# A change to a kernel

A Trainium2 kernel in raw Bass. Each change is traced through the code before it is run; then its result is given, and at the end why.

## The inputs

From the reference program:

~~~python
kernel_name = 'mk_flamingo_gated_d4_seqx_r8_579d6e'
~~~

The reference program's inputs, by name, type and shape:

~~~text
x: float32 [4, 256, 128]
ctx_1024: float32 [4, 64, 128]
mask_Bx1x1xS2_ff0: float32 [4, 1, 1, 64]
mask_SxS_bc0: bool [256, 256]
g_xattn: float32 [4]
g_ffn: float32 [4]
L0_xattn_query_kernel: float32 [16, 128, 64]
L0_xattn_key_kernel: float32 [16, 128, 64]
L0_xattn_value_kernel: float32 [16, 128, 64]
L0_xattn_projection_kernel: float32 [16, 64, 128]
L0_xattn_projection_bias: float32 [128]
L0_ffn_W1: float32 [512, 128]
L0_ffn_b1: float32 [512]
L0_ffn_W2: float32 [128, 512]
L0_ffn_b2: float32 [128]
L0_ffn_scale: float32 []
L1_xattn_WQ: float32 [128, 1024]
L1_xattn_bQ: float32 [1024]
L1_xattn_WK: float32 [128, 1024]
L1_xattn_bK: float32 [1024]
L1_xattn_WV: float32 [128, 1024]
L1_xattn_bV: float32 [1024]
L1_xattn_WO: float32 [1024, 128]
L1_xattn_bO: float32 [128]
L1_ffn_expert_tokens: float32 [8, 128]
L1_ffn_W1: float32 [8, 128, 512]
L1_ffn_b1: float32 [8, 512]
L1_ffn_W2: float32 [8, 512, 512]
L1_ffn_b2: float32 [8, 512]
L1_ffn_W3: float32 [8, 512, 128]
L1_ffn_b3: float32 [8, 128]
L2_xattn_Wq: float32 [128, 128]
L2_xattn_bq: float32 [128]
L2_xattn_Wk: float32 [128, 128]
L2_xattn_bk: float32 [128]
L2_xattn_Wv: float32 [128, 128]
L2_xattn_bv: float32 [128]
L2_ffn_gate_w: float32 [8, 128]
L2_ffn_gate_up_proj: float32 [8, 1024, 128]
L2_ffn_down_proj: float32 [8, 128, 512]
L3_xattn_Wq: float32 [128, 128]
L3_xattn_Wk: float32 [128, 128]
L3_xattn_Wv: float32 [128, 128]
L3_xattn_hist_W: float32 [128, 256]
L3_xattn_hist_b: float32 [256]
L3_xattn_hist_ln_g: float32 [256]
L3_xattn_hist_ln_b: float32 [256]
L3_xattn_ctx_W1: float32 [256, 64]
L3_xattn_ctx_b1: float32 [64]
L3_xattn_ctx_W2: float32 [64, 1]
L3_xattn_ctx_b2: float32 [1]
L3_xattn_kg_W1: float32 [256, 128]
L3_xattn_kg_b1: float32 [128]
L3_xattn_kg_ln_g: float32 [128]
L3_xattn_kg_ln_b: float32 [128]
L3_xattn_kg_W2: float32 [128, 144]
L3_xattn_kg_b2: float32 [144]
L3_xattn_proj_W: float32 [128, 128]
L3_xattn_proj_b: float32 [128]
L3_ffn_router_w: float32 [8, 128]
L3_ffn_gate_w: float32 [8, 128, 256]
L3_ffn_up_w: float32 [8, 128, 256]
L3_ffn_down_w: float32 [8, 256, 128]
~~~

## The kernel

This version passes the check below. Parts that the changes do not touch are left out, as marked.

~~~python
import numpy as np
import concourse.bass as bass
from concourse import mybir
from contextlib import ExitStack, nullcontext
F32 = mybir.dt.float32
BF16 = mybir.dt.bfloat16
I32 = mybir.dt.int32
U32 = mybir.dt.uint32
U8 = mybir.dt.uint8
ALU = mybir.AluOpType
ACT = mybir.ActivationFunctionType
AX = mybir.AxisListType.X
P = 128
B, S, D = 4, 256, 128
T = B * S
NT = T // P
C = 64
EPS = 1e-5
def idle_matmuls(pe, keep, bank, times):
    for _ in range(times):
        pe.matmul(bank[:, 0:P], keep.identity[:], keep.iota[:], start=True, stop=True)
def clear_banks(pe, keep, banks):
    pe.wait_ge(keep.zero_made, 1)
    for bank in banks:
# ... lines 25 to 28 left out
    for engine in (block.sync, block.scalar, block.vector, block.tensor):
# ... lines 30 to 32 left out
        self.sem, self.n, self.top, self.mark = sem, 0, None, 0
    def add(self, instruction, by=1):
# ... lines 35 to 59 left out
class Scope:
# ... lines 61 to 87 left out
    def psum(self, name, shape, dtype=F32):
        return self.memory.enter_context(self.nc.psum_tensor(f"{self.name}_{name}", shape, dtype))
# ... lines 90 to 98 left out
def entry_tables(nc, keep, bank):
    with Scope(nc, "tables") as s:
        zeroed, identity_made = s.sem("zeroed"), s.sem("identity_made")
        with s.block() as block:
            @block.gpsimd
            def _(pool):
                pool.iota(keep.iota[:], pattern=[[1, P]], base=0, channel_multiplier=0,
                          allow_small_or_imprecise_dtypes=True)
                pool.iota(keep.iota_tiles[:], pattern=[[P, TILES]], base=0, channel_multiplier=0,
                          allow_small_or_imprecise_dtypes=True)
                pool.iota(keep.row[:], pattern=[[1, CHOSEN], [CHOSEN, NT]], base=FIRST_ROW, channel_multiplier=CHOSEN * NT,
                          allow_small_or_imprecise_dtypes=True)
                pool.iota(keep.spare[:], pattern=[[P, TILES]], base=SPARE, channel_multiplier=1,
                          allow_small_or_imprecise_dtypes=True)
                pool.memset(keep.identity[:], 0.0).then_inc(zeroed, 1)
# ... lines 114 to 116 left out
                pool.affine_select(out=keep.identity[:], in_=keep.identity[:], compare_op=ALU.not_equal, fill=1.0,
                                   base=0, pattern=[[-1, P]], channel_multiplier=1).then_inc(identity_made, 1)
            @block.tensor
            def _(pe):
                pe.wait_ge(identity_made, 1)
                idle_matmuls(pe, keep, bank, 7)
# ... lines 123 to 144 left out
        self.keep = keep
# ... lines 146 to 207 left out
        self.keep, self.w, self.scale, self.scores_rhs, self.values_rhs = keep, w, scale, scores_rhs, values_rhs
# ... lines 209 to 223 left out
        w, cols, before = self.w, slice(p * P, (p + 1) * P), self.kv_before[p]
# ... lines 225 to 361 left out
def latent_attention(nc, keep, name, scores_rhs, values_rhs, score_bias, rows, query, query_scale, alone, load_ahead, tables_ahead,
                     table_gate, route_of):
    heads, pairs, width, ring = 16, 8, 18, 3
    with Scope(nc, name) as s:
# ... lines 366 to 372 left out
        ps_scores = s.psum("ps_scores", [P, 2, heads, C])
        ps_turned = s.psum("ps_turned", [P, 2, 4, P])
        ps_out, ps_more = s.psum("ps_out", [P, 512]), s.psum("ps_more", [P, 512])
        parts = [slice(0, 2), slice(2, 4), slice(4, 8)]
        part_of = [0, 0, 1, 1, 2, 2, 2, 2]
        turned = [ps_turned[:, n].rearrange("p c k -> p (c k)") for n in range(2)]
        xn_banks, q_banks = [turned[0], turned[1], ps_more], [ps_out, turned[0], turned[1]]
# ... lines 380 to 382 left out
        sem = {n: s.sem(n) for n in names}
# ... lines 384 to 387 left out
        route = route_of(s, [v[:].rearrange("p t k -> p (t k)") for v in (xn_t, xn, q_t)],
                         (free[0], ps_more), (free[1], free[2]), *turned)
        def x_done(t):
            return sem["x_done"], t + 1
        with s.block() as block:
# ... lines 393 to 419 left out
            def _(pe):
                def turn_xn(n):
                    tiles = range(NT)[parts[n]]
                    pe.wait_ge(sem["xn_ready"], tiles[-1] + 1)
                    for c, t in enumerate(tiles):
                        mm = pe.transpose(xn_banks[n][:, c * P:(c + 1) * P], xn[:, t, :], keep.identity[:])
# ... lines 426 to 443 left out
                def turn_probs(t):
                    pe.wait_ge(sem["exp_done"], (alone + 1) * (t + 1))
                    for half in range(2):
# ... lines 447 to 450 left out
                        for p in range(4 * half, 4 * half + 4):
                            mm = pe.transpose(ps_turned[:, half, p % 4, :],
                                              e[:, t % ring, 2 * p:2 * p + 2, :].rearrange("p h k -> p (h k)"),
                                              keep.identity[:])
# ... lines 455 to 474 left out
                def turn_back(t):
# ... lines 476 to 480 left out
                    for n in range(2):
                        mm = pe.transpose(back[:, n * P:(n + 1) * P], out_t[:, t % 2, n, :], keep.identity[:])
# ... lines 483 to 520 left out
                idle_matmuls(pe, keep, route.idle, 3)
# ... lines 522 to 638 left out
def wide_attention(nc, keep, name, shared, ps, ops, gate, norm, e, alone, load_ahead, next_heads=None, lora_read=None,
                   route_of=None):
    heads, pairs, ring = 16, 8, 3
    with Scope(nc, name) as s:
# ... lines 643 to 652 left out
        sem = {n: s.sem(n) for n in names}
# ... lines 654 to 656 left out
        with s.block() as block:
# ... lines 658 to 680 left out
            def _(pe):
# ... lines 682 to 695 left out
                def turn_probs(t):
                    pe.wait_ge(sem["probs_ready"], t + 1)
                    for half in range(2):
# ... lines 699 to 702 left out
                        for p in range(4 * half, 4 * half + 4):
                            mm = pe.transpose(ps_turned[:, half, p % 4, :],
                                              e[:, t % ring, 2 * p:2 * p + 2, :].rearrange("p h k -> p (h k)"),
                                              keep.identity[:])
# ... lines 707 to 755 left out
                if route:
# ... lines 757 to 764 left out
                    idle_matmuls(pe, keep, route.idle, 3)
# ... lines 766 to 885 left out
RING = 8
class Routes:
    def __init__(self, nc, s, name, placed, placed_in_earlier=(), weighed=True):
# ... lines 889 to 892 left out
        self.scatters_after = [self.scatters_before[u] + scatters(placed, u) for u in range(RING)]
        self.scattered_by = [self.scatters_before[j % RING] + scatters(placed, j % RING, j) for j in range(TILES)]
        self.placed, self.late, self.weighed = placed, len(placed), weighed
        self.slot_weight = s.sb(f"{name}_slot_weight", [P, NT, 2]) if weighed else None
# ... lines 897 to 899 left out
        self.tokens = nc.dram_tensor(f"{name}_tokens", [T, D + 2 if weighed else D], F32, kind="Internal").ap()
# ... lines 901 to 921 left out
class RouteTables:
    def __init__(self, nc, s):
        self.before, self.ones = s.sb("before", [P, P], BF16), s.sb("ones", [P, P], BF16)
# ... lines 925 to 928 left out
    def gpsimd(self, pool, keep):
        pool.memset(self.ones[:], 1.0).then_inc(self.set, 1)
        pool.memset(self.lower[:], 1.0).then_inc(self.set, 1)
        pool.tensor_scalar(self.place[:], keep.iota[:], CENTRE, None, ALU.add).then_inc(self.made, 1)
# ... lines 933 to 941 left out
class Route:
    groups = ((0, 4), (4, 6), (6, 8))
    units = ((0, 3), (3, 5), (5, 6), (6, 7), (7, 8))
    def __init__(self, s, nc, keep, routes, router_t, gate, weighted, regions, turned, scored, counts, order):
        self.keep, self.routes, self.router_t, self.gate, self.weighted = keep, routes, router_t, gate, weighted
        self.turned, self.scored, self.counts, self.order, self.idle = turned, scored, counts, order, turned[0]
# ... lines 948 to 972 left out
        self.sem = {n: s.sem("route_" + n) for n in names}
        self.steps = Tally(self.sem["steps"])
        self.router_at = scored[0][:, 0:EXPERTS]
    def prepare(self, pool):
        made = self.sem["prepared"]
        pool.tensor_scalar(self.centring, self.keep.identity[:], -1.0 / P, None, ALU.add).then_inc(made, 1)
# ... lines 979 to 991 left out
    def turn(self, pe, n, ready):
# ... lines 993 to 995 left out
        for t in range(first, end):
            pe.wait_ge(*ready(t))
            mm = pe.transpose(self.turned[n % 2][:, (t - first) * P:(t - first + 1) * P], self.keep.x[:, t, :], self.keep.identity[:])
        mm.then_inc(self.sem["x_turned"], 1)
    def keep_turned(self, act, n):
        first, end = self.units[n]
        act.wait_ge(self.sem["x_turned"], n + 1)
        act.activation(self.xt[:, first:end, :].rearrange("p t k -> p (t k)"), self.turned[n % 2][:, 0:(end - first) * P], ACT.Copy)            .then_inc(self.sem["x_kept"], 1)
# ... lines 1004 to 1023 left out
    def choose(self, dve, g):
# ... lines 1025 to 1035 left out
        steps.add(dve.tensor_tensor(self.chosen[:, :, of, :],
                                    self.keep.iota[:, None, None, 0:EXPERTS].to_broadcast([P, CHOSEN, end - first, EXPERTS]),
# ... lines 1038 to 1060 left out
    def sync(self, sp):
        routes, sem = self.routes, self.sem
# ... lines 1063 to 1071 left out
        if routes.weighed:
# ... lines 1073 to 1079 left out
        sem, weight = self.sem, self.routes.weight
# ... lines 1081 to 1126 left out
    def list_rows(self, pe, idle):
        idle_matmuls(pe, self.keep, self.idle, idle)
# ... lines 1129 to 1134 left out
    def number(self, dve):
        keep, routes, steps, tables = self.keep, self.routes, self.steps, self.keep.route_tables
# ... lines 1137 to 1153 left out
        slots = self.slot_f.rearrange("p k t -> p (k t)")[:, :, None].to_broadcast([P, n, 8])
        then(dve.tensor_scalar(self.start, slots, ROUNDING, ROUNDING, ALU.add, ALU.subtract))
        then(dve.tensor_tensor(self.within, slots, self.start, ALU.subtract))
# ... lines 1157 to 1171 left out
        then(dve.tensor_tensor(self.past, keep.iota[:, 0:TILES, None].to_broadcast([P, TILES, EXPERTS - 1]),
# ... lines 1173 to 1185 left out
def move_tiles(pool, keep, sem, routes, slots, results, lag, beside=None):
    def scatter(j):
        u = j % RING
        pool.wait_ge(sem["result_kept"], j + 1)
        pool.indirect_dma_start(routes.results, bass.IndirectOffsetOnAxis(ap=routes.row_of[:, j:j + 1], axis=0),
                                results[:, u, :], None).then_inc(keep.scattered[u], 16)
    scattered = [j for j in range(TILES) if j not in routes.placed]
    for j in range(TILES):
        u = j % RING
        if j >= RING:
            pool.wait_ge(sem["weighed" if routes.weighed else "turned"], j - RING + 1)
            if routes.weighed:
                pool.wait_ge(sem["turned"], j - RING + 1)
            pool.wait_ge(keep.gathered[u], routes.gathers_before[u] + 16 * (j // RING))
        pool.indirect_dma_start(slots[:, u, :], None, routes.tokens,
# ... lines 1201 to 1213 left out
def wait_result_free(engine, keep, sem, routes, j):
    if j < RING:
        return
    if j - RING in routes.placed:
        engine.wait_ge(sem["placed"], routes.placed.index(j - RING) + 1)
    else:
        engine.wait_ge(keep.scattered[j % RING], routes.scattered_by[j])
def gelu_experts(nc, keep, name, routes, w, b1, b2, conv_weights, taps, load_ahead, next_operands, combine):
# ... lines 1222 to 1224 left out
    with Scope(nc, name) as s:
        slots, slots_t = s.sb("slots", [P, RING, D]), s.sb("slots_t", [P, 2, P])
# ... lines 1227 to 1229 left out
        ps = s.psum("ps", [P, 6, 512])
# ... lines 1231 to 1234 left out
        late_tiles = list(routes.placed)
        row_of, second = s.sb("row_of", [P, late]), s.sb("second", [P, late])
        second_i, onehot = s.sb("second_i", [P, late], U32), s.sb("onehot", [P, late, NT, P])
        distance = s.sb("distance", [P, late, NT])
        ps_x, ps_y = ps[:, 0], ps[:, 1]
        ps_1, ps_2 = [ps[:, 2], ps[:, 3]], [ps[:, 4], ps[:, 5]]
        names = ["turned", "slots_kept", "own1_kept", "own2_kept", "hidden1_made", "act1_done", "hidden2_made", "act2_done",
                 "result_made", "result_kept", "slot_steps", "onehot_made"]
        sem = {n: s.sem(n) for n in names}
        with s.block() as block:
            @block.gpsimd
            def _(pool):
# ... lines 1247 to 1249 left out
                move_tiles(pool, keep, sem, routes, slots, results, 8, beside)
            block.sync(load_ahead)
            @block.tensor
            def _(pe):
                def turn_slots(j, u, round, first=False):
                    pe.wait_ge(keep.gathered[u], 16 * (round + 1) + routes.gathers_before[u])
                    if not first:
                        pe.wait_ge(sem["slots_kept"], j)
                    pe.transpose(ps_x[:, 0:P], slots[:, u, :], keep.identity[:]).then_inc(sem["turned"], 1)
                def layer1(j, u, first=False):
                    pe.wait_ge(sem["slots_kept"], j + 1)
# ... lines 1261 to 1263 left out
                    for c in range(chunks):
                        mm = pe.matmul(ps_1[u][:, c * P:(c + 1) * P], own1[:, u, c, :], slots_t[:, u, :],
# ... lines 1266 to 1277 left out
                def layer3(j, u, e, first=False):
                    pe.wait_ge(sem["act2_done"], chunks * (j + 1))
                    if not first:
                        pe.wait_ge(sem["result_kept"], j)
                    for c in range(chunks):
                        mm = pe.matmul(ps_y[:, 0:D], act2[:, u, c, :],
                                       w3[:, bass.ds(e, 1), c, :].rearrange("d a h -> d (a h)"),
                                       start=(c == 0), stop=(c == chunks - 1))
                    mm.then_inc(sem["result_made"], 1)
                idle_matmuls(pe, keep, ps_y, 14)
# ... lines 1288 to 1314 left out
                for n, late_tile in enumerate(late_tiles):
                    pe.wait_ge(sem["onehot_made"], n + 1)
                    pe.wait_ge(sem["result_kept"], late_tile + 1)
                    for t in range(NT):
                        mm = pe.matmul(combine.late[t // 4][:, (t % 4) * D:(t % 4 + 1) * D], onehot[:, n, t, :],
# ... lines 1320 to 1323 left out
                idle_matmuls(pe, keep, ps_x, 18)
            @block.scalar
            def _(act):
# ... lines 1327 to 1336 left out
                def gelu2(j, u, first=False):
                    gelu(j, u, sem["hidden2_made"], sem["result_made"], ps_2, act2, b2, sem["act2_done"], first)
# ... lines 1339 to 1350 left out
            def _(dve):
                def own_weights(j, u, first=False):
                    e = expert_index(dve, routes, j)
                    if not first:
                        dve.wait_ge(sem["hidden1_made"], j - 1)
                    dve.tensor_copy(own1[:, u], w1[:, bass.ds(e, 1), :].rearrange("d a (c h) -> d (a c) h", h=P))\
                        .then_inc(sem["own1_kept"], 1)
                    if not first:
                        dve.wait_ge(sem["hidden2_made"], j - 1)
                    dve.tensor_copy(own2[:, u], w2[:, bass.ds(e, 1), :, :].rearrange("d a c h -> d (a c) h"))\
                        .then_inc(sem["own2_kept"], 1)
                def keep_slots(j, u, first=False):
                    dve.wait_ge(sem["turned"], j + 1)
                    if not first:
                        dve.wait_ge(sem["hidden1_made"], j - 1)
                    dve.tensor_copy(slots_t[:, u, :], ps_x[:, 0:P]).then_inc(sem["slots_kept"], 1)
                def keep_result(j, u):
                    e = expert_index(dve, routes, j)
                    dve.wait_ge(sem["result_made"], j + 1)
                    wait_result_free(dve, keep, sem, routes, j)
                    dve.tensor_tensor(results[:, u, :], ps_y[:, 0:D],
                                      b3[:, bass.ds(e, 1), :].rearrange("p a d -> p (a d)"), ALU.add)\
                        .then_inc(sem["result_kept"], 1)
                steps = Tally(sem["slot_steps"])
                def late_distances():
                    first = late_tiles[0]
                    steps.add(dve.tensor_copy(row_of[:], routes.row_of[:, first:TILES]))
                    steps.add(dve.tensor_scalar(second_i[:], routes.row_of[:, first:TILES], 1, None, ALU.bitwise_and))
                    steps.wait(dve)
                    steps.add(dve.tensor_copy(second[:], second_i[:]))
                    steps.wait(dve)
                    steps.add(dve.tensor_tensor(second[:], row_of[:], second[:], ALU.add))
                    steps.wait(dve)
                    steps.add(dve.tensor_scalar(row_of[:], second[:], 0.5 / NT, -1.0 / NT, ALU.mult, ALU.add))
                    steps.wait(dve)
                    for n in range(late):
                        steps.add(dve.tensor_scalar(distance[:, n, :], keep.iota_tiles[:, 0:NT], -1.0 / (NT * P),
                                                    row_of[:, n:n + 1], ALU.mult, ALU.add))
                    steps.wait(dve)
                def mark(n):
                    dve.tensor_tensor(onehot[:, n], keep.iota[:, None, :].to_broadcast([P, NT, P]),
                                      distance[:, n, :, None].to_broadcast([P, NT, P]), ALU.is_equal)\
                        .then_inc(sem["onehot_made"], 1)
                dve.wait_ge(w.loaded, 80)
                own_weights(0, 0, True)
                keep_slots(0, 0, True)
                own_weights(1, 1, True)
                keep_slots(1, 1, True)
                keep_slots(2, 0)
                for j in range(1, TILES - 2):
                    own_weights(j + 1, (j + 1) % 2)
                    keep_slots(j + 2, j % 2)
                    if j >= 2:
                        keep_result(j - 2, (j - 2) % RING)
                    kernels.vector(dve, j)
                    latent.vector(dve, j)
                    if j == 3:
                        late_distances()
                    if 5 <= j < 5 + late:
                        mark(j - 5)
                j = TILES - 2
                own_weights(j + 1, 0)
                for n in range(j - 2, TILES):
                    if n > j - 2:
                        latent.spread_keys(dve, n - j + 1)
                    if n == j:
                        latent.spread_keys(dve, B - 1)
                    if n == j - 1:
                        latent.finish_values(dve)
                    keep_result(n, n % RING)
def gated_experts(nc, keep, name, routes, w_in, w_out, loaded, loads, combine, beside_results=None):
    width = w_in.shape[2] // 2
    chunks, late = width // P, routes.late
    banks = 2 * width // 512
    with Scope(nc, name) as s:
        slots, slots_t = s.sb("slots", [P, RING, D + 2]), s.sb("slots_t", [P, 2, P])
        own, gated = s.sb("own", [P, 2, 2 * chunks, P]), s.sb("gated", [P, 2, chunks, P])
        results = s.sb("results", [P, RING, D])
        second_i, second = s.sb("second_i", [P, TILES], U32), s.sb("second", [P, TILES])
        row_f, token_f = s.sb("row_f", [P, TILES]), s.sb("token_f", [P, TILES])
        slot_gain, distance = s.sb("slot_gain", [P, RING]), s.sb("distance", [P, late, NT])
# ... lines 1432 to 1443 stand in the diff
        with s.block() as block:
            @block.gpsimd
            def _(pool):
                move_tiles(pool, keep, sem, routes, slots, results, 7)
            @block.tensor
            def _(pe):
                def turn_slots(j):
                    if j >= TILES:
# ... lines 1452 to 1460 stand in the diff
                    pe.wait_ge(sem["slots_kept"], j + 1)
                    pe.wait_ge(sem["own_kept"], j + 1)
                    if j >= 2:
                        pe.wait_ge(sem["gated_ready"], j - 1)
                    for c in range(2 * chunks):
                        mm = pe.matmul(ps_in[:, j % 2, c * P:(c + 1) * P], own[:, j % 2, c, :], slots_t[:, j % 2, :],
                                       start=True, stop=True)
                    mm.then_inc(sem["in_made"], 1)
                def down(j, e):
                    pe.wait_ge(sem["gated_ready"], j + 1)
                    if j >= 2:
                        pe.wait_ge(sem["result_kept"], j - 1)
                    for c in range(chunks):
                        mm = pe.matmul(ps_y[:, j % 2, 0:D], gated[:, j % 2, c, :],
                                       w_out[:, bass.ds(e, 1), c, :].rearrange("d a h -> d (a h)"),
                                       start=(c == 0), stop=(c == chunks - 1))
                    mm.then_inc(sem["result_made"], 1)
                def clear_late():
                    clear_banks(pe, keep, combine.late)
                def place(n, banks=range(2)):
                    j = late_tiles[n]
                    if banks[0] == 0:
                        pe.wait_ge(sem["onehot_made"], n + 1)
                        pe.wait_ge(sem["result_kept"], j + 1)
                    for bank in banks:
                        for t in range(4 * bank, 4 * bank + 4):
                            mm = pe.matmul(combine.late[bank][:, (t % 4) * D:(t % 4 + 1) * D], onehot[:, n, t, :],
                                           results[:, j % RING, :], start=False, stop=(n == late - 1),
                                           skip_group_check=True)
                        if n == late - 1:
                            mm.then_inc(combine.late_made, 1)
                        elif bank:
                            mm.then_inc(sem["placed"], 1)
                def beside(j):
                    if due and late_tiles[due[0][0]] <= j - 2:
# ... lines 1496 to 1503 stand in the diff
                turn_slots(0)
                up(0)
                turn_slots(1)
                if own_late_banks:
                    clear_late()
                for j in range(TILES):
                    up(j + 1)
                    if own_late_banks:
                        beside(j)
                    turn_slots(j + 2)
                    down(j, e)
                    if j + 1 < TILES:
                        e = expert_index(pe, routes, j + 1)
                if not own_late_banks:
                    pe.wait_ge(sem["gated_ready"], late_tiles[0] + 1)
                    clear_late()
                for n, bank in sorted(due, key=lambda d: (late_tiles[d[0]] > TILES - 3, d[1], d[0])):
                    place(n, (bank,))
            @block.scalar
            def _(act):
                def own_weights(j):
                    if j >= TILES:
                        return
                    e = expert_index(act, routes, j)
                    if j >= 2:
                        act.wait_ge(sem["in_made"], j - 1)
                    act.activation(own[:, j % 2].rearrange("d c h -> d (c h)"),
                                   w_in[:, bass.ds(e, 1), :].rearrange("d a h -> d (a h)"), ACT.Copy)\
                        .then_inc(sem["own_kept"], 1)
                def silu(j):
                    act.wait_ge(sem["in_made"], j + 1)
                    if j >= 2:
                        act.wait_ge(sem["result_made"], j - 1)
                    act.activation(gated[:, j % 2].rearrange("p c k -> p (c k)"), ps_in[:, j % 2, 0:width], ACT.Silu)\
                        .then_inc(sem["silu_done"], 1)
                act.wait_ge(loaded, loads)
                own_weights(0)
                own_weights(1)
                for j in range(TILES):
                    silu(j)
                    own_weights(j + 2)
            @block.vector
            def _(dve):
                def keep_slots(j):
                    if j >= TILES:
                        return
# ... lines 1550 to 1556 stand in the diff
                    dve.scalar_tensor_tensor(out=slot_gain[:, u:u + 1], in0=slots[:, u, D + 1:D + 2],
                                             scalar=second[:, j:j + 1], in1=slots[:, u, D:D + 1], op0=ALU.mult,
                                             op1=ALU.add).then_inc(sem["weighed"], 1)
                def multiply(j):
                    dve.wait_ge(sem["silu_done"], j + 1)
                    dve.tensor_tensor(gated[:, j % 2].rearrange("p c k -> p (c k)"),
                                      gated[:, j % 2].rearrange("p c k -> p (c k)"), ps_in[:, j % 2, width:2 * width],
                                      ALU.mult).then_inc(sem["gated_ready"], 1)
                def keep_result(j):
                    dve.wait_ge(sem["result_made"], j + 1)
                    wait_result_free(dve, keep, sem, routes, j)
                    dve.wait_ge(sem["weighed"], j + 1)
                    dve.tensor_scalar(results[:, j % RING, :], ps_y[:, j % 2, 0:D], slot_gain[:, j % RING:j % RING + 1],
                                      None, ALU.mult).then_inc(sem["result_kept"], 1)
                steps = Tally(sem["slot_steps"])
                def late_distances():
                    steps.add(dve.tensor_copy(row_f[:], routes.row_of[:]))
                    steps.wait(dve)
                    steps.add(dve.tensor_tensor(token_f[:], row_f[:], second[:], ALU.add))
                    steps.wait(dve)
                    steps.add(dve.tensor_scalar(row_f[:], token_f[:], 0.5 / NT, -1.0 / NT, ALU.mult, ALU.add))
                    steps.wait(dve)
                    for n, j in enumerate(late_tiles):
                        steps.add(dve.tensor_scalar(distance[:, n, :], keep.iota_tiles[:, 0:NT], -1.0 / (NT * P),
# ... lines 1581 to 1587 stand in the diff
                steps.wait(dve)
                steps.add(dve.tensor_copy(second[:], second_i[:]))
                steps.wait(dve)
                late_distances()
                keep_slots(0)
                keep_slots(1)
                multiply(0)
                keep_slots(2)
                for j in range(1, TILES):
                    multiply(j)
                    keep_result(j - 1)
                    if beside_results and j >= 8:
                        beside_results(dve, j - 8)
                    keep_slots(j + 2)
                    if j in marked_before:
                        mark(marked_before[j])
                keep_result(TILES - 1)
class Combine:
    def __init__(self, keep, s, routes, out=None):
        self.keep, self.routes, self.out = keep, routes, out
        self.mine = s.sb("mine", [P, NT, CHOSEN, D])
        self.loaded = [s.sem(f"loaded{b}") for b in range(B)]
        self.added, self.stored, self.done = s.sem("added"), s.sem("stored"), s.sem("done")
    def load(self, sp, chosen=range(B)):
        for u in range(RING):
            sp.wait_ge(self.keep.scattered[u], self.routes.scatters_after[u])
        rows = self.routes.results[FIRST_ROW:SPARE, :].rearrange("(p t k) d -> p t (k d)", k=CHOSEN, p=P)
        mine = self.mine[:].rearrange("p t k d -> p t (k d)")
        for b in chosen:
            sp.dma_start(mine[:, 2 * b:2 * b + 2, :], rows[:, 2 * b:2 * b + 2, :]).then_inc(self.loaded[b], 16)
    def add(self, block, rows=None):
        x = self.keep.x
        def add_equal(dve):
            for b in range(B):
                dve.wait_ge(self.loaded[b], 16)
                dve.tensor_tensor(self.mine[:, 2 * b:2 * b + 2, 0, :], self.mine[:, 2 * b:2 * b + 2, 0, :],
                                  self.mine[:, 2 * b:2 * b + 2, 1, :], ALU.add).then_inc(self.added, 1)
            for b in range(B):
                dve.wait_ge(self.added, b + 1)
                scaled(dve, b, self.mine[:, 2 * b:2 * b + 2, 0, :], self.added)
            for b in range(B):
                dve.wait_ge(self.late_made, 1 + b // 2)
                dve.wait_ge(self.added, B + b + 1)
                scaled(dve, b, late_rows(b), self.done)
                if b:
                    weighted_stats(dve, b - 1)
            weighted_stats(dve, B - 1)
        def late_rows(b):
            return self.late[b // 2][:, (b % 2) * 2 * D:(b % 2 + 1) * 2 * D].rearrange("p (t d) -> p t d", d=D)
        def scaled(dve, b, what, done):
            dve.scalar_tensor_tensor(out=x[:, 2 * b:2 * b + 2, :], in0=what, scalar=self.routes.weight[:, 0, 0:1],
                                     in1=x[:, 2 * b:2 * b + 2, :], op0=ALU.mult, op1=ALU.add).then_inc(done, 1)
        def add_last(dve):
            for k in range(CHOSEN):
                for b in range(B):
                    if k == 0:
                        dve.wait_ge(self.loaded[b], 16)
                    else:
                        dve.wait_ge(self.added, b + 1)
                    dve.tensor_tensor(x[:, 2 * b:2 * b + 2, :], x[:, 2 * b:2 * b + 2, :],
                                      self.mine[:, 2 * b:2 * b + 2, k, :], ALU.add).then_inc(self.added, 1)
            for n in range(B):
                dve.wait_ge(self.late_made, 1 + n // 2)
                dve.wait_ge(self.added, B + n + 1)
                dve.tensor_tensor(x[:, 2 * n:2 * n + 2, :], x[:, 2 * n:2 * n + 2, :], late_rows(n), ALU.add)\
                    .then_inc(self.done, 1)
        def add_weighted(dve):
            for k in range(CHOSEN):
                for b in range(B):
                    if k == 0:
                        dve.wait_ge(self.loaded[b], 16)
                    else:
                        dve.wait_ge(self.added, b + 1)
                    dve.tensor_tensor(x[:, 2 * b:2 * b + 2, :], x[:, 2 * b:2 * b + 2, :],
                                      self.mine[:, 2 * b:2 * b + 2, k, :], ALU.add).then_inc(self.added, 1)
            for n in range(B):
                dve.wait_ge(self.late_made, 1 + n // 2)
                dve.wait_ge(self.added, B + n + 1)
                dve.tensor_tensor(x[:, 2 * n:2 * n + 2, :], x[:, 2 * n:2 * n + 2, :],
                                  self.late[n // 2][:, (n % 2) * 2 * D:(n % 2 + 1) * 2 * D].rearrange("p (t d) -> p t d", d=D),
# ... lines 1668 to 1679 left out
        def _(dve):
            if self.out is not None:
                add_last(dve)
            elif self.routes.weighed:
# ... lines 1684 to 1729 left out
class ConvKernels:
    def __init__(self, s, keep, w, taps):
        heads, wide, inner = 16, 2 * D, 64
        self.keep, self.w, self.taps = keep, w, taps
# ... lines 1734 to 1743 left out
        self.ps = s.psum("ps_kernels", [P, 2, 512])
# ... lines 1745 to 1749 left out
        self.sem = {n: s.sem("k_" + n) for n in names}
        self.steps = Tally(self.sem["eh_steps"])
    def gpsimd(self, pool, n):
        sem, ones = self.sem, self.ones
# ... lines 1754 to 1768 left out
    def tensor(self, pe, j):
        heads, wide, inner = 16, 2 * D, 64
        sem, w, ps, keep, eh = self.sem, self.w, self.ps, self.keep, self.eh
# ... lines 1772 to 1777 left out
        if j == 4:
            pe.wait_ge(sem["eh_ready"], 1)
            for c in range(2):
                for u in range(2):
                    mm = pe.transpose(ps[:, 1, (2 * c + u) * P:(2 * c + u + 1) * P], eh[:, u, c * P:(c + 1) * P],
                                      keep.identity[:])
# ... lines 1784 to 1813 left out
        if j == 14:
            pe.wait_ge(sem["kp_ready"], 1)
            pe.transpose(ps[:, 1, 0:B], self.kp[:], keep.identity[0:B, 0:B]).then_inc(sem["kp_turned"], 1)
# ... lines 1817 to 1819 left out
        if j == 18:
            pe.wait_ge(sem["k_ready"], 1)
            for b in range(B):
                mm = pe.matmul(ps[:, b // 2, (b % 2) * 256:(b % 2) * 256 + heads * TAPS],
                               keep.identity[0:B, b:b + 1].to_broadcast([B, P]),
# ... lines 1825 to 1827 left out
        inner, sem = 64, self.sem
# ... lines 1829 to 1847 left out
        sem, w, ps, eh, aw, kp, kernels, steps = self.sem, self.w, self.ps, self.eh, self.aw, self.kp, self.softmaxed, self.steps
# ... lines 1849 to 1930 left out
def conv_attention_any_mask(nc, a, keep, name, taps, gate, rows):
    heads, wide = 16, 8
    scale = float(wide) ** -0.5
    with Scope(nc, name) as s:
        ps = s.psum("ps", [P, 8, 512])
# ... lines 1936 to 1949 left out
        names = ["loaded", "mask_loaded", "tables", "tables_done", "q_made", "q_kept", "v_kept", "k_ready",
                 "spread", "scores_made", "scored_ready", "kernel_steps", "kernel_ready", "conv_made", "biased", "topped",
                 "exp_done", "turned", "turned_kept", "mixed_made", "inverted", "band_made", "mixed_ready", "mixed_turned",
                 "mixed_kept", "out_made", "changed", "x_done"]
        sem = {n: s.sem(n) for n in names}
        with s.block() as block:
# ... lines 1956 to 1988 left out
            def _(pe):
                with pe.If(keep.flags["pe"] > 0):
                    norm.tensor(pe)
                    for free in ("conv_made", "turned", "mixed_made"):
# ... lines 1993 to 1995 left out
                    with pe.Fori(0, B) as b:
# ... lines 1997 to 2002 left out
                        for u in range(2):
                            mm = pe.transpose(ps[:, 4, u * D:(u + 1) * D], e[:, 0, u * P:(u + 1) * P], keep.identity[:])
                        mm.then_inc(sem["q_made"], 1)
                        with pe.Fori(0, heads) as h:
# ... lines 2007 to 2026 left out
                            for u in range(2):
                                for j in range(2):
                                    mm = pe.transpose(ps[:, 7, (2 * u + j) * P:(2 * u + j + 1) * P],
                                                      e[:, u, j * P:(j + 1) * P], keep.identity[:])
                            mm.then_inc(sem["turned"], 1)
# ... lines 2032 to 2038 left out
                        for u in range(2):
                            mm = pe.transpose(ps[:, 2, u * P:(u + 1) * P], mixed[:, u, :], keep.identity[:])
# ... lines 2041 to 2057 left out
            def _(dve):
                with dve.If(keep.flags["dve"] > 0):
# ... lines 2060 to 2071 left out
                    with dve.Fori(0, B) as b:
# ... lines 2073 to 2082 left out
                        with dve.Fori(0, heads) as h:
# ... lines 2084 to 2104 left out
                            dve.wait_ge(sem["turned"], n + 1)
# ... lines 2106 to 2109 left out
                            dve.wait_ge(sem["turned"], n + 2)
# ... lines 2111 to 2135 left out
        sem = {n: s.sem(n) for n in names}
# ... lines 2137 to 2181 left out
class CausalTables:
    def __init__(self, s, keep, weights, taps):
        heads, wide, R, G, Q = HEADS, WIDE, ROW_BLOCKS, GROUPS, QUADRANT
        self.keep, self.weights, self.taps = keep, weights, taps
# ... lines 2186 to 2215 left out
    def gpsimd_masks(self, pool):
# ... lines 2217 to 2220 left out
        steps.add(pool.iota(self.place_i[:], pattern=[[0, R]], base=0, channel_multiplier=1))
# ... lines 2222 to 2239 left out
        pool.tensor_copy(self.identity_bf[:], self.keep.identity[:]).then_inc(self.tables_made, 1)
# ... lines 2241 to 2253 left out
    def vector(self, dve, n):
# ... lines 2255 to 2275 left out
        if n in (2, 3):
            dve.wait_ge(made, 5)
            for c in range(2 * n - 4, 2 * n - 2):
                dve.tensor_scalar(self.below_bf[:, c, :], self.keep.iota[:], self.bound[:, 0, c:c + 1], -1e30, ALU.is_ge,
                                  ALU.mult).then_inc(made, 1)
                dve.tensor_scalar(self.above_bf[:, c, :], self.keep.iota[:], self.bound[:, 1, c:c + 1], -1e30, ALU.is_le,
# ... lines 2282 to 2290 left out
def conv_attention_causal(nc, a, keep, name, scores_rhs, w, tables, gate, rows, combine, route_of,
# ... lines 2292 to 2298 left out
    with Scope(nc, name) as s:
        ps = s.psum("ps", [P, 8, 512])
# ... lines 2301 to 2324 left out
        sem = {n: s.sem(n) for n in names}
# ... lines 2326 to 2347 left out
        with s.block() as block:
# ... lines 2349 to 2383 left out
            def _(pe):
                with pe.If(keep.flags["pe"] < 1):
                    for b in range(B):
                        idle_matmuls(pe, keep, ps[:, 6], 4)
                        pe.wait_ge(combine.done, b + 1)
                    idle_matmuls(pe, keep, ps[:, 6], 4)
# ... lines 2390 to 2394 left out
                    for n, (what, at, which, _) in enumerate(jobs):
# ... lines 2396 to 2416 left out
                        elif what == "turn":
                            if at >= 4:
                                idle_matmuls(pe, keep, bank(n), 3)
                            pe.wait_ge(*read_of("rows", at))
                            pe.wait_ge(*read_of("ahead", at // 4))
                            for g in range(G):
                                mm = pe.transpose(bank(n)[:, g * P:(g + 1) * P],
                                                  q_rows[:, at, G * g:G * (g + 1), :].rearrange("p r d -> p (r d)"),
                                                  keep.identity[:])
# ... lines 2426 to 2434 left out
                        else:
                            pe.wait_ge(*read_of("near", 0))
                            for t in range(2):
                                mm = pe.transpose(bank(n)[:, t * P:(t + 1) * P], near_t[:, t * P:(t + 1) * P], keep.identity[:])
# ... lines 2439 to 2447 left out
                    def turn_centred(m):
                        pe.wait_ge(sem["topped"], m + 1)
                        for g in range(G):
                            mm = pe.transpose(ps[:, 7, g * P:(g + 1) * P],
                                              q_rows[:, m, G * g:G * (g + 1), :].rearrange("p r d -> p (r d)"),
                                              keep.identity[:])
                        mm.then_inc(sem["misc_made"], 1)
                    def turn_mixed(m):
                        pe.wait_ge(sem["mixed_ready"], m + 1)
                        pe.transpose(ps[:, 7, 0:P], mixed[:, m % 2, :], keep.identity[:]).then_inc(sem["misc_made"], 1)
# ... lines 2458 to 2517 left out
                    def turn_back(unit):
# ... lines 2519 to 2522 left out
                        for g in range(G):
                            mm = pe.transpose(ps[:, 6, g * P:(g + 1) * P], out_t[:, m % 2, g, :], keep.identity[:])
                        mm.then_inc(sem["back_made"], 1)
                    scores(0)
                    idle_matmuls(pe, keep, ps[:, 6], 8)
# ... lines 2528 to 2530 left out
                    idle_matmuls(pe, keep, ps[:, 6], 8)
# ... lines 2532 to 2573 left out
                idle_matmuls(pe, keep, route.idle, 3)
# ... lines 2575 to 2790 left out
class Keep:
    def __init__(self, nc, s):
        self.x = s.sb("x", [P, NT, D])
        self.ctx_t = s.sb("ctx_t", [P, B * C])
        self.identity = s.sb("identity", [P, P])
        self.gates = s.sb("gates", [P, 2 * B])
        self.neg_half, self.zero_bf = s.sb("neg_half", [P, 16]), s.sb("zero_bf", [P, 1], BF16)
        self.iota = s.sb("iota", [P, P])
# ... lines 2799 to 2806 left out
        self.routes = [Routes(nc, s, "ffn1", PLACED1, weighed=False), Routes(nc, s, "ffn2", PLACED2, (PLACED1,)),
# ... lines 2808 to 2831 left out
        self.keep, self.w, self.scale, self.gate, self.ps, self.ps_free = keep, w, scale, gate, ps, ps_free
# ... lines 2833 to 2839 left out
        self.sem = {n: s.sem("l_" + n) for n in names}
    def gpsimd(self, pool, n):
        sem, head_mask, wide = self.sem, self.head_mask, self.wide
# ... lines 2843 to 2854 left out
        sem, values_rhs, wide = self.sem, self.values_rhs, self.wide
# ... lines 2856 to 2873 left out
        sem, ps = self.sem, self.ps
# ... lines 2875 to 2884 left out
        sem, wide = self.sem, self.wide
# ... lines 2886 to 2899 left out
        sem = self.sem
# ... lines 2901 to 2910 left out
        sem = self.sem
# ... lines 2912 to 2918 left out
class Normed:
    def __init__(self, s, keep, bank_a, bank_b, xt=None, rows=None, xn=None, lift=0.0):
        self.keep, self.banks, self.padded, self.lift = keep, (bank_a, bank_b), xt is not None, lift
# ... lines 2922 to 2938 left out
    def turn_half(self, pe, half):
        for t in range(4 * half, 4 * half + 4):
            pe.wait_ge(self.xn_ready, t + 1)
            mm = pe.transpose(self.banks[half][:, (t % 4) * P:(t % 4 + 1) * P], self.xn[:, t, :],
                              self.keep.identity[:])
# ... lines 2944 to 2969 left out
def lora_and_keys(nc, keep, name, ps, w, gate, ops, next_norm, room, warm):
    with Scope(nc, name) as s:
# ... lines 2972 to 2981 left out
        sem = {n: s.sem(n) for n in names}
        with s.block() as block:
# ... lines 2984 to 2991 left out
            def _(pe):
                def even(b):
                    if b:
                        pe.wait_ge(sem["own_made"], 8 * b)
                    for j in range(8):
                        mm = pe.matmul(ps[:, j // 4, (j % 4) * D:(j % 4 + 1) * D],
                                       keep.identity[:, 1 + 2 * j:2 + 2 * j].to_broadcast([P, P]),
# ... lines 2999 to 3157 left out
def program(nc, a, out):
    with Scope(nc, "keep") as s:
        keep = Keep(nc, s)
# ... lines 3161 to 3167 left out
        with Scope(nc, "experts1") as own:
            w = GeluWeights(own)
            with Scope(nc, "heads1") as early:
# ... lines 3171 to 3182 left out
                with Scope(nc, "attention0") as q:
# ... lines 3184 to 3191 left out
                    with Together(nc), Scope(nc, "entry") as own0:
                        ps = own0.psum("ps", [P, 8, 512])
# ... lines 3194 to 3201 left out
                with Scope(nc, "attention1") as q:
# ... lines 3203 to 3211 left out
                    with Together(nc), Scope(nc, "second") as own1:
                        ps = own1.psum("ps", [P, 8, 512])
# ... lines 3214 to 3318 left out
~~~

## The check

Each version is built for the chip and then run in the instruction-level simulator with its race detector on. The run must end, and the outputs must be finite and agree with the reference within bounds. A version can fail by a data race, a semaphore race, a deadlock, NaN or inf, wrong values, a read of memory that it has not written, or a refusal by the build. The simulator fills memory that was never written with NaN and refuses most reads of bytes that still belong to an earlier tile. The race detector takes semaphore waits and drains, with what follows from them, as order. Queue order serves between TensorE's matmuls and transposes, except in the row-tile case below; on another engine it does not order a compute instruction's write after an earlier compute instruction's read, whatever the distance. It also counts as data races, when nothing orders them, two engines on one PSUM bank and 32-partition quadrant, reads included; two matmuls from different row tiles of one tiling mode into one bank and quadrant; and two Pool instructions in which different Q7 cores both read or both write the same 16 partitions, the cores being counted from each operand's start partition. A wait on an engine's compute instruction covers its earlier compute instructions. Most reads of SBUF or PSUM bytes last written under another tensor's name are refused, padding included.

## Change 1, to the kernel above

~~~diff
--- before.py
+++ after.py
@@ -1432,12 +1432,13 @@
         onehot = s.sb("onehot", [P, late, NT, P])
         late_tiles = list(routes.placed)
         ps_in = s.psum("ps_in", [P, 2, banks * 512])
-        ps_x, ps_y = s.psum("ps_x", [P, 2, 512]), s.psum("ps_y", [P, 2, 512])
+        ps_x, ps_y = s.psum("ps_x", [P, 512]), s.psum("ps_y", [P, 2, 512])
+        iota = s.psum("iota", [P, 512])[:, 0:P]
         own_late_banks = 2 * width < 1024
         flat = s.psum("ps_late", [P, 2 * 512])[:] if own_late_banks else ps_in[:, late_tiles[0] % 2]
         combine.late = [flat[:, 512 * n:512 * n + 512] for n in range(2)]
         combine.late_made = s.sem("late_made")
-        names = ["weighed", "slot_steps", "onehot_made", "turned", "slots_kept", "own_kept", "in_made", "silu_done", "gated_ready", "result_made", "result_kept", "placed"]
+        names = ["weighed", "slot_steps", "onehot_made", "turned", "slots_kept", "own_kept", "in_made", "silu_done", "gated_ready", "result_made", "result_kept", "placed", "iota_made"]
         sem = {n: s.sem(n) for n in names}
         marked_before = {max(1, j - 4): n for n, j in enumerate(late_tiles)}
         assert len(marked_before) == late
@@ -1452,9 +1453,9 @@
                         return
                     u = j % RING
                     pe.wait_ge(keep.gathered[u], 16 * (j // RING + 1) + routes.gathers_before[u])
-                    if j >= 2:
-                        pe.wait_ge(sem["slots_kept"], j - 1)
-                    pe.transpose(ps_x[:, j % 2, 0:P], slots[:, u, 0:D], keep.identity[:]).then_inc(sem["turned"], 1)
+                    if j:
+                        pe.wait_ge(sem["slots_kept"], j)
+                    pe.transpose(ps_x[:, 0:P], slots[:, u, 0:D], keep.identity[:]).then_inc(sem["turned"], 1)
                 def up(j):
                     if j >= TILES:
                         return
@@ -1496,8 +1497,9 @@
                         n, bank = due.pop(0)
                         place(n, (bank,))
                     else:
-                        idle_matmuls(pe, keep, ps_x[:, j % 2], 2)
+                        idle_matmuls(pe, keep, ps_x, 2)
                 due = [(n, bank) for n in range(late) for bank in range(2)]
+                pe.matmul(iota, keep.identity[:], keep.iota[:], start=True, stop=True).then_inc(sem["iota_made"], 1)
                 idle_matmuls(pe, keep, ps_y[:, 0], 14)
                 pe.wait_ge(loaded, loads)
                 e = expert_index(pe, routes, 0)
@@ -1550,7 +1552,7 @@
                     dve.wait_ge(sem["turned"], j + 1)
                     if j >= 2:
                         dve.wait_ge(sem["in_made"], j - 1)
-                    dve.tensor_copy(slots_t[:, j % 2, :], ps_x[:, j % 2, 0:P]).then_inc(sem["slots_kept"], 1)
+                    dve.tensor_copy(slots_t[:, j % 2, :], ps_x[:, 0:P]).then_inc(sem["slots_kept"], 1)
                     u = j % RING
                     if j >= RING:
                         dve.wait_ge(sem["result_kept"], j - RING + 1)
@@ -1581,7 +1583,8 @@
                                                     row_f[:, j:j + 1], ALU.mult, ALU.add))
                 def mark(n):
                     steps.wait(dve)
-                    dve.tensor_tensor(onehot[:, n], keep.iota[:, None, :].to_broadcast([P, NT, P]),
+                    dve.wait_ge(sem["iota_made"], 1)
+                    dve.tensor_tensor(onehot[:, n], iota[:, None, :].to_broadcast([P, NT, P]),
                                       distance[:, n, :, None].to_broadcast([P, NT, P]), ALU.is_equal)\
                         .then_inc(sem["onehot_made"], 1)
                 steps.add(dve.tensor_scalar(second_i[:], routes.row_of[:], 1, None, ALU.bitwise_and))
~~~

### Trace

1. The diff, hunk by hunk.
   - Hunk 1: `ps_x` shrinks from `[P, 2, 512]` to `[P, 512]`. A PSUM tensor `iota`, `[P, 512]` sliced to 0:P, is added, and a semaphore `iota_made`.
   - Hunk 2: `turn_slots(j)` waits `slots_kept >= j` for j ≥ 1, where it waited for j-1 from j = 2. The transpose goes to the one `ps_x` bank.
   - Hunk 3: the idle matmuls in `beside` go to that bank. One matmul of `keep.identity` with `keep.iota` into `iota` is added ahead of the idle matmuls on `ps_y[:, 0]`, and increments `iota_made`.
   - Hunk 4: `keep_slots` reads `ps_x[:, 0:P]`.
   - Hunk 5: `mark` waits `iota_made >= 1` and reads PSUM `iota` in place of SBUF `keep.iota`.

2. PSUM space. One bank is 512 fp32 per partition and there are 8.
   - For width 256, `banks = 1`: `ps_in` 2, `ps_x` 1, `ps_y` 2, `iota` 1, `ps_late` 2, in all 8.
   - For width 512, `banks = 2`: `ps_in` 4, `ps_x` 1, `ps_y` 2, `iota` 1, in all 8, with `combine.late` lying in `ps_in`.
   - The sum equals the old one, since `ps_x` gave up the bank that `iota` takes. Each tensor fills whole banks, so `iota` shares its bank with nothing.

3. `combine.late` is read by `Combine.add` in a later phase, which writes other PSUM at the time (`idle_matmuls(pe, keep, ps[:, 6], 4)`). Does the late region move? `ps_in` is allocated first, and what is allocated between `ps_in` and `ps_late` was 4 banks and is 1 + 2 + 1 = 4 banks. With allocation in order, neither possible late region moves.

4. Single `ps_x`, first trips: can a transpose overwrite data that VectorE has not copied?
   - `turn_slots(0)` has no `slots_kept` wait. It writes `ps_x` and brings `turned` to 1.
   - `up(0)` waits `slots_kept >= 1`, which is the copy of tile 0.
   - `turn_slots(1)` waits `slots_kept >= 1`, already met. It writes `ps_x` after that copy, and `turned` is 2.
   - VectorE runs `keep_slots(0)` on `turned >= 1` and `keep_slots(1)` on `turned >= 2`. Each copy follows its own transpose, and the next transpose follows the copy.

5. Loop j = 0: `up(1)` waits `slots_kept >= 2`, so both copies are done. `beside(0)` may write idle data into `ps_x`; then `turn_slots(2)` waits `slots_kept >= 2`, writes, and `turned` becomes 3. VectorE's `keep_slots(2)` waits `turned >= 3`, and `in_made >= 1` from `up(0)`. The idle matmuls are earlier on TensorE's queue, and the transpose overwrites columns 0:128 after them, PSUM writes landing in issue order. The wait on the transpose covers the idle ones.

6. Middle trip, j = 5: `up(6)` waits `slots_kept >= 7`, which is tiles 0 to 6. The newest transpose issued is tile 6, by `turn_slots(6)` in trip 4. The bank is therefore idle at `beside(5)`, and `turn_slots(7)` waits `slots_kept >= 7`. Between that transpose and its copy TensorE issues `down(5)` and then `up(7)`, which waits `slots_kept >= 8` before the next `beside`. Only `ps_y` is written meanwhile.

7. Last trips: at j = TILES-2, `up(TILES-1)` waits `slots_kept >= TILES`, and `turn_slots(TILES)` returns. At j = TILES-1 `up(TILES)` returns without a wait, so does `beside` meet an unread transpose? All TILES copies were waited for one trip earlier. No reader remains, and the idle writes are ordered.

8. Could the tighter wait deadlock? `turn_slots(j+2)` needs `slots_kept >= j+2`, and `up(j+1)` earlier on the same queue has just needed the same value. The new wait adds nothing that was not already required, at j = 1 as well. VectorE's copy of tile j+1 depends on `turned` j+2 and `in_made` j, both issued before. No cycle.

   The bare new matmul has no wait ahead of it in `gated_experts`' tensor section, so nothing in that section can keep `iota_made` from reaching 1.

9. Operands of the new matmul: `keep.identity` and `keep.iota` are [128,128] fp32 in SBUF, made by Pool in `entry_tables`, where TensorE waited `identity_made` on an instruction behind the iotas. The next line's `idle_matmuls` reads the same two. The product is identity transposed times iota: each output is one value 0..127 times 1.0 plus zeros, exact. `start=True` overwrites, so stale bits and data do not matter. The output is fp32 with 128 columns inside one bank.

10. `mark` now reads `iota[:, None, :].to_broadcast([P, NT, P])` with `distance` from SBUF. The Trainium skill allows a VectorE instruction at most one tensor input from PSUM; here there is exactly one. `onehot` is written to SBUF. The 128 columns read are the 128 columns written, under the name `iota`. Shapes are [128,8,128] on all three operands, and slicing an AP again is also what `flat` does. `is_equal` sees the same numbers as before, so one-hot rows are unchanged.

11. Ordering and bank conflict on `iota`: the only writer in this phase is the single matmul, and `dve.wait_ge(sem["iota_made"], 1)` precedes every read. The increment rides on the matmul itself, which the Trainium skill says fires on completion. ScalarE touches `ps_in` only. The semaphore has one increment and a threshold of 1, so no other increment can meet it.

12. Entry to the phase: the first TensorE write now hits the `iota` bank, where an earlier attention phase may have had a reader. The idle matmuls on `ps_y` already opened `gated_experts`' tensor section without a wait. The code that ends a block is left out; nothing printed shows an earlier phase's reader still active here.

13. Weighing: the riskiest new access is the idle matmul of `beside(j)` into the only `ps_x` bank. It is closed by `pe.wait_ge(sem["slots_kept"], j + 1)` inside `up(j+1)`. The second is the PSUM read in `mark`, closed by `iota_made`. What remains is the unseen phase entry and one more semaphore. The forecast is that the version passes.

Verdict before the run: it passes the check (chance of passing: 90 in 100).

### Result

The version passed the check. It also gave the right result on a Trainium2 chip.

## Why change 1 passed

A near version failed with a data race:

~~~text
PsumBankConflict: PSUM bank conflict (core 0): DVE READ(gated3_ps_y) and the earlier PE WRITE(gated3_ps_y) both use PSUM bank 3, partitions 0-31, and nothing orders them: the earlier instruction is PE instruction #2971 and engine DVE is only synchronized with PE instructions through #2965.
Prior Instruction I-13536 :  PE Matmult out=[dt.float32@gated3_ps_y_set+128:[[1024, 128], [1, 128]]] in=[dt.float32@keep_iota_set:[[128, 128], [1, 128]], dt.float32@keep_identity_set:[[128, 128], [1, 128]]] start_tensor_calc=True stop_tensor_calc=True tile_size=(128, 128) tile_position=(0, 0) 
[cut]
~~~

From that version to this one:

~~~diff
--- before.py
+++ after.py
@@ -1498,5 +1498,5 @@
                         place(n, (bank,))
                     else:
-                        idle_matmuls(pe, keep, ps_y[:, (j + 1) % 2, P:2 * P], 2)
+                        idle_matmuls(pe, keep, ps_x, 2)
                 due = [(n, bank) for n in range(late) for bank in range(2)]
                 pe.matmul(iota, keep.identity[:], keep.iota[:], start=True, stop=True).then_inc(sem["iota_made"], 1)
~~~

The easiest place to break was the filler write `idle_matmuls(pe, keep, ps_x, 2)` into the only `ps_x` bank. Just before `beside(j)`, `up(j + 1)` runs `pe.wait_ge(sem["slots_kept"], j + 1)` with its own j one higher, so `slots_kept >= j + 2`. By then only tiles 0 to j+1 have been transposed, and all are copied: no VectorE read of that bank is pending. The next copy waits for the next transpose, which lies behind the fillers on TensorE.

The near version aimed the filler at `ps_y[:, (j + 1) % 2, P:2 * P]`. That is the bank `down(j - 1)` filled, and `keep_result(j - 1)` may still be reading its columns 0:D. The waits that cover that read, `slots_kept >= j + 3` in `up(j + 2)` and `result_kept >= j` in `down(j + 1)`, come later (`down(j)` waits only for `keep_result(j - 2)`), so no line orders that VectorE read and the filler.

The message fits: the write starts at `gated3_ps_y_set+128`, so it is in the first `ps_y` bank (odd j), and it gives PSUM bank 3, which follows two banks of `ps_in` and one of `ps_x`. The reader is likely `keep_result`, the only VectorE reader of `ps_y`. Disjoint columns do not help: the deciding rule, from the message and the Trainium skill's PSUM page, counts bank and 32-partition quadrant.

The trace in hindsight. The forecast was right, and for the real cause. Steps 5 to 7 decided it: `up(j+1)` requires `slots_kept >= j+2` before the filler, recounted as 2 at j = 0, 7 at j = 5 and TILES at j = TILES-2. Step 13 named that filler as the riskiest access.



Step 8 gives the waits of the copy but not the multiply and `keep_result` ahead of it on VectorE's queue; these hang on earlier TensorE work, so its conclusion stands. Step 12 rested on left-out lines about how a phase opens, and step 3 on in-order allocation; the pass settles both for the check. The chip run gave the right result too.

To carry over. When filler matmuls are moved to another PSUM bank, find the last reader of that bank on another engine and the wait that TensorE has already passed for it; writing columns that the reader does not touch gives no protection.
